# A change to a kernel

A Trainium2 kernel in Tile for eight cores. Each change is traced through the code before it is run; then its result is given, and at the end why.

## The inputs

From the reference program:

~~~python
kernel_name = 'mk_flamingo_gated_d1_seqx_r4_5069a5'
~~~

The reference program's inputs, by name, type and shape, before any split over the cores:

~~~text
x: bfloat16 [8, 512, 256]
ctx_1024: bfloat16 [8, 512, 256]
g_xattn: bfloat16 [1]
g_ffn: bfloat16 [1]
L0_xattn_Wq: bfloat16 [256, 256]
L0_xattn_Wkv: bfloat16 [32, 256]
L0_xattn_Wc: bfloat16 [256, 256]
L0_ffn_gate_w: bfloat16 [256, 8]
L0_ffn_w1: bfloat16 [8, 256, 1024]
L0_ffn_b1: bfloat16 [8, 1024]
L0_ffn_w2: bfloat16 [8, 1024, 256]
L0_ffn_b2: bfloat16 [8, 256]
~~~

## The kernel

This version passes the check below. Parts that the changes do not touch are left out, as marked.

~~~python
import contextlib
import concourse.bass as bass
import concourse.tile as tile
from concourse import mybir
from concourse.libnrt import PhysicalAddress
from concourse.replica_groups import get_dma_mask_from_physical, logical_to_physical_core_id
F32 = mybir.dt.float32
BF = mybir.dt.bfloat16
U32 = mybir.dt.uint32
AF = mybir.ActivationFunctionType
OP = mybir.AluOpType
AX = mybir.AxisListType
CAP = 96
GATHERED = (8, 4)
EPS = 1e-5
BANKS = {"L": 3, "S": 2, "O": 2, "V": 1, "E": 2}
def input_shard_spec():
    b = ("core_a", "core_b", "hbm")
    return {"x": (b, None, None), "ctx_1024": (b, None, None)}
def kernel(tc, ins, outs):
    nc = tc.nc
    out = outs[0]
    V, A, G, T, S = nc.vector, nc.scalar, nc.gpsimd, nc.tensor, nc.sync
    with (
        tc.sbuf_pool(name="cst", bufs=1) as cst,
        tc.sbuf_pool(name="wts", bufs=1) as wts,
        tc.sbuf_pool(name="act", bufs=1) as act,
        tc.sbuf_pool(name="wrk", bufs=4) as wrk,
        tc.sbuf_pool(name="exp", bufs=4) as exp,
        tc.sbuf_pool(name="lng", bufs=2) as lng,
        tc.sbuf_pool(name="min4", bufs=4) as min4,
        tc.psum_pool(name="ps", bufs=1) as ps,
        tc.tile_pool(name="dram", bufs=1, space=bass.MemoryType.DRAM) as dram,
        tc.manual_schedule(),
    ):
        def sb(shape, dt, name, pool=act, **k):
            return pool.tile(shape, dt, name=name, **k)
        phase = []
        def new_phase(name):
            if phase:
                phase.pop().close()
            st = contextlib.ExitStack()
            st.pool = st.enter_context(tc.psum_pool(name=name, bufs=1))
            phase.append(st)
        def pt(tag, shape, dt=F32, name=None):
            attention = tag == "S" and phase[0].pool.name == "psa"
            return (ps if tag in "OV" else phase[0].pool).tile(shape, dt, name=name or ("p" + tag), tag=tag,
                                                              bufs=1 if attention else BANKS[tag])
        new_phase("psp")
        x_sb = sb([128, 4, 256], BF, "x_sb")
        c_sb = sb([128, 4, 256], BF, "c_sb")
        wq = sb([128, 2, 256], BF, "wq")
        wkv = sb([32, 256], BF, "wkv")
        wc = sb([128, 2, 256], BF, "wc")
        gw = sb([128, 2, 8], BF, "gw")
        b1r = sb([64, 128], BF, "b1r")
        b2 = sb([8, 256], BF, "b2")
        gg = sb([128, 2], BF, "gg")
        tg = sb([128, 2], F32, "tg")
        tmp1 = sb([128, 1], F32, "tmp1")
        V.memset(tmp1[:], 0.0)
        cin = ins["ctx_1024"][0].rearrange("(p t) d -> p t d", t=4)
        S.dma_start(out=wq[:], in_=ins["L0_xattn_Wq"].rearrange("(k p) d -> p k d", p=128))
        A.dma_start(out=c_sb[:, 0:2, :], in_=cin[:, 0:2, :])
        S.dma_start(out=c_sb[:, 2:4, :], in_=cin[:, 2:4, :])
        A.dma_start(out=x_sb[:], in_=ins["x"][0].rearrange("(p t) d -> p t d", t=4))
        A.activation(tmp1[:], tmp1[:], AF.Exp)
        S.dma_start(out=wkv[:], in_=ins["L0_xattn_Wkv"][:, :])
        S.dma_start(out=wc[:], in_=ins["L0_xattn_Wc"].rearrange("(k p) d -> p k d", p=128))
        S.dma_start(out=gg[:, 0:1], in_=ins["g_xattn"][None, :].to_broadcast([128, 1]))
        S.dma_start(out=gg[:, 1:2], in_=ins["g_ffn"][None, :].to_broadcast([128, 1]))
        S.dma_start(out=gw[:], in_=ins["L0_ffn_gate_w"].rearrange("(k p) e -> p k e", p=128))
        S.dma_start(out=b1r[:], in_=ins["L0_ffn_b1"].rearrange("e (f p) -> (e f) p", p=128))
        S.dma_start(out=b2[:], in_=ins["L0_ffn_b2"][:, :])
        b2s = sb([CAP, 8, 256], BF, "b2s")
        S.dma_start(out=b2s[:], in_=ins["L0_ffn_b2"][None, :, :].to_broadcast([CAP, 8, 256]))
        w1s, w2s = [], []
        for e in range(8):
# ... lines 79 to 92 left out
        V.memset(mean[:], 1.0 / 256)
        G.affine_select(out=ident[:], in_=onesb[:], compare_op=OP.is_equal, fill=0.0, base=0,
                        pattern=[[-1, 128]], channel_multiplier=1)
        G.affine_select(out=tri0[:], in_=onesb[:], compare_op=OP.is_gt, fill=0.0, base=0,
                        pattern=[[1, 128]], channel_multiplier=-1)
        G.affine_select(out=tri[:], in_=tri0[:], compare_op=OP.not_equal, fill=-256.0, base=0,
                        pattern=[[-1, 128]], channel_multiplier=1)
        iota = sb([128, 256], BF, "iota", cst)
        G.iota(iota[:, 0:192], pattern=[[1, 192]], base=-256, channel_multiplier=0,
               allow_small_or_imprecise_dtypes=True)
        G.iota(iota[:, 192:256], pattern=[[1, 64]], base=-128, channel_multiplier=0,
               allow_small_or_imprecise_dtypes=True)
        iota8 = sb([128, 2, 2, 8], F32, "iota8", cst)
        G.iota(iota8[:], pattern=[[0, 4], [1, 8]], base=0, channel_multiplier=0,
               allow_small_or_imprecise_dtypes=True)
        base8 = sb([128, 2, 8], F32, "base8", cst)
        G.iota(base8[:], pattern=[[0, 2], [CAP, 8]], base=256, channel_multiplier=0,
               allow_small_or_imprecise_dtypes=True)
        hm = sb([128, 8], F32, "hm", cst)
        hmt = sb([128, 8], F32, "hmt", cst)
        G.affine_select(out=hmt[:], in_=onesf[:, 0:8], compare_op=OP.is_ge, fill=0.0, base=0,
                        pattern=[[-16, 8]], channel_multiplier=1)
        G.affine_select(out=hm[:], in_=hmt[:], compare_op=OP.is_ge, fill=0.0, base=15,
                        pattern=[[16, 8]], channel_multiplier=-1)
# ... lines 117 to 121 left out
        for hf in range(2):
# ... lines 123 to 126 left out
        def rstd_of(mv, n, name):
            rs = sb([128, n], F32, name + "rs")
            ve = sb([128, n], F32, name + "ve")
            G.tensor_scalar(ve[:], mv[:, :, 1], EPS, None, op0=OP.add)
            G.tensor_tensor(rs[:], ve[:], nhalf[:, 0:n], op=OP.pow)
            return rs
        def warm(tag, n):
            fill(pt(tag, [128, 512], name="warm"), n)
        def fill(bank, n):
            for i in range(n):
                T.matmul(bank[:], lhsT=onesb[:], rhs=onesb[:, None, :].to_broadcast([128, 4, 128]), start=True, stop=True)
# ... lines 138 to 144 left out
        for k in range(2):
            V.bn_aggr(mvqs[k][:], sts[k][:])
        for k in range(2):
            V.tensor_scalar(wqcs[k][:], wq[:, k, :], mvqs[k][:, 0:1], None, op0=OP.subtract)
        def transposes(src, tag):
            ps2 = [pt(tag, [128, 512], BF, name="tr") for d in range(2)]
            for d in range(2):
                for t in range(4):
                    T.transpose(ps2[d][:, t * 128:(t + 1) * 128], src[:, t, d * 128:(d + 1) * 128], ident[:])
            return ps2
        cT_ps = transposes(c_sb, "S")
        w_ps = pt("L", [128, 2, 288], BF, name="wkvq")
        for d in range(2):
            T.transpose(w_ps[:, d, 256:288], wkv[:, d * 128:(d + 1) * 128], ident[0:32, 0:32])
        for k in range(2):
            for d in range(2):
                T.transpose(w_ps[:, d, k * 128:(k + 1) * 128], wq[:, k, d * 128:(d + 1) * 128], ident[:])
        xr_ps = transposes(x_sb, "L")
        cTs = [sb([128, 512], BF, f"cT{d}") for d in range(2)]
        wqT = sb([128, 2, 256], BF, "wqT")
        wkvT = sb([128, 2, 144], BF, "wkvT")
        gks = [sb([128, 512], BF, f"gk{m}") for m in range(2)]
        xrs = [sb([128, 512], BF, f"xr{m}") for m in range(2)]
        g_ps = [pt("O", [128, 512]) for m in range(2)]
        mvs = [sb([128, 2, 2], F32, f"mv1_{hf}") for hf in range(2)]
        def stats1(t):
            st = sb([128, 6], F32, "st1", wrk)
            V.bn_stats(st[:], x_sb[:, t, :])
            V.bn_aggr(mvs[t // 2][:, t % 2, :], st[:])
        A.copy(cTs[0][:], cT_ps[0][:])
        V.tensor_copy(cTs[1][:], cT_ps[1][:])
        for m in range(2):
            for k in range(2):
                T.matmul(g_ps[m][:], lhsT=wqcs[k][:, m * 128:(m + 1) * 128], rhs=cTs[k][:], start=(k == 0), stop=(k == 1))
        A.copy(xrs[0][:], xr_ps[0][:])
        stats1(0)
        V.tensor_copy(xrs[1][:], xr_ps[1][:])
        stats1(1)
        A.copy(gks[0][:], g_ps[0][:])
        V.tensor_copy(gks[1][:], g_ps[1][:])
        stats1(2)
        A.copy(wkvT[:, :, 0:128].rearrange("p k (r i) -> p k r i", r=8),
               w_ps[:, :, None, 256:272].to_broadcast([128, 2, 8, 16]))
        A.copy(wkvT[:, :, 128:144], w_ps[:, :, 272:288])
        A.copy(wqT[:], w_ps[:, :, 0:256])
        rss = {}
        def rstd1(hf):
            rss[hf] = rstd_of(mvs[hf], 2, f"a{hf}")
# ... lines 193 to 199 left out
        def score(t, k):
            T.matmul(scs[t][:], lhsT=xrs[k][:, t * 128:(t + 1) * 128], rhs=gks[k][:], start=(k == 0), stop=(k == 1))
        def sign(t):
            V.tensor_reduce(nmxs[t][:], scs[t][:], axis=AX.X, op=OP.max, negate=(t < 3))
            if t == 3:
                V.tensor_scalar(sgns[t][:], scs[t][:], nmxs[t][:], 0.0, op0=OP.is_equal, op1=OP.add, accum_out=ssums[1][:])
                return
            A.activation(sgns[t][:], scs[t][:], AF.Sign, bias=nmxs[t][:], accum_out=ssums[t // 3][:, t % 3:t % 3 + 1])
        def tie(c):
            if c == 0:
                V.tensor_scalar(tiess[c][:], ssums[c][:], 512.0, None, op0=OP.add)
            with nc.allow_low_precision("0/1 row weights"):
                V.reciprocal(rws[c][:], (tiess if c == 0 else ssums)[c][:])
        kp = sb([128, 4, 128], BF, "kp")
        vp = sb([128, 4, 16], F32, "vp")
        kv_pss = []
        def kvproj(jj):
            kv_ps = pt("S", [128, 2, 256])
            for j in range(2):
                jb = jj * 2 + j
                for k in range(2):
                    T.matmul(kv_ps[:, j, 0:144], lhsT=cTs[k][:, jb * 128:(jb + 1) * 128], rhs=wkvT[:, k, :],
                             start=(j == 0 and k == 0), stop=(j == 1 and k == 1), skip_group_check=True)
            kv_pss.append(kv_ps)
        xhs = [sb([128, 2, 256], BF, f"xh{hf}") for hf in range(2)]
        def normx(t):
            hf, c = divmod(t, 2)
            V.tensor_scalar(xhs[hf][:, c, :], x_sb[:, t, :], mvs[hf][:, c, 0:1], rss[hf][:, c:c + 1],
                            op0=OP.subtract, op1=OP.mult)
        xTs = [sb([128, 2, 256], BF, f"xT{hf}") for hf in range(2)]
        qTs = [sb([128, 2, 256], BF, f"qT{hf}") for hf in range(2)]
        xTp = {}
        def xtrans(hf):
            xTp[hf] = pt("S", [128, 2, 2, 128], BF)
            for t in range(2):
                for d in range(2):
                    T.transpose(xTp[hf][:, d, t, :], xhs[hf][:, t, d * 128:(d + 1) * 128], ident[:])
        def qproj(hf):
            q_ps = pt("S", [128, 2, 256])
            for m in range(2):
                for k in range(2):
                    T.matmul(q_ps[:, m, :], lhsT=wqT[:, k, m * 128:(m + 1) * 128], rhs=xTs[hf][:, k, :],
                             start=(m == 0 and k == 0), stop=(m == 1 and k == 1), skip_group_check=True)
            if hf == 0:
                A.copy(qTs[hf][:], q_ps[:])
            else:
                V.tensor_copy(qTs[hf][:], q_ps[:])
        wcT = sb([128, 2, 256], BF, "wcT")
        b1T = sb([128, 64], F32, "b1T")
        gwc = sb([128, 2, 8], BF, "gwc")
        htg = sb([128, 2], F32, "htg")
        for t in range(4):
            for k in range(2):
                score(t, k)
            if t == 1:
                kvproj(0)
                kvproj(1)
        for jj in range(2):
            A.copy(kp[:, jj * 2:jj * 2 + 2, :], kv_pss[jj][:, :, 0:128])
            A.copy(vp[:, jj * 2:jj * 2 + 2, :], kv_pss[jj][:, :, 128:144])
        wcT_ps = pt("O", [128, 2, 256], BF)
        for k in range(2):
            for d in range(2):
                T.transpose(wcT_ps[:, d, k * 128:(k + 1) * 128], wc[:, k, d * 128:(d + 1) * 128], ident[:])
        b1_ps = pt("O", [128, 64], BF)
        T.transpose(b1_ps[:], b1r[:], ident[0:64, 0:64])
        warm("S", 7)
        for t in range(4):
            sign(t)
        A.activation(tg[:], gg[:], AF.Tanh)
        A.activation(wcT[:], wcT_ps[:], AF.Copy, scale=tg[:, 0:1])
        A.copy(b1T[:], b1_ps[:])
        tie(1)
        tie(0)
        normx(0)
        normx(1)
        cn_ps = pt("L", [128, 4])
        def counts(t):
            rw = rws[t // 3][:, t % 3:t % 3 + 1]
            if t < 3:
                T.matmul(cn_ps[:], lhsT=onesb[:], rhs=rw.to_broadcast([128, 4]), start=(t == 0), stop=False,
                         skip_group_check=True)
            for j in range(4):
                T.matmul(cn_ps[:, j:j + 1], lhsT=sgns[t][:, j * 128:(j + 1) * 128], rhs=rw,
                         start=False, stop=(j == 3 and t == 3), skip_group_check=True)
        for t in range(4):
            counts(t)
        xtrans(0)
# ... lines 288 to 304 left out
        for j in range(4):
            V.tensor_scalar(Ps[j][:], iota[:], rk[:, j:j + 1], None, op0=OP.is_equal)
        stats1(3)
        rstd1(1)
# ... lines 309 to 314 left out
        def kmask(r):
            a, b = 2 * r, 2 * r + 1
            V.tensor_scalar(ksts[r][:, 0:192], kTb[:, 0:192], hm[:, a:a + 1], None, op0=OP.mult)
            V.tensor_scalar(ksts[r][:, 192:384], kTb[:, 128:320], hm[:, b:b + 1], None, op0=OP.mult)
        V.tensor_copy(kTb[:, 0:192], kT_ps[:])
        A.activation(ksts[0][:, 192:256], kTb[:, 128:192], AF.Copy, scale=hm[:, 1:2])
        V.tensor_scalar(ksts[0][:, 0:192], kTb[:, 0:192], hm[:, 0:1], None, op0=OP.mult)
        V.tensor_copy(kTb[:, 192:320], kTb[:, 0:128])
        kmask(1)
        V.tensor_scalar(ksts[0][:, 256:384], kTb[:, 0:128], hm[:, 1:2], None, op0=OP.mult)
        kmask(2)
        kmask(3)
        vx = sb([128, 4, 17], BF, "vx")
        V.tensor_tensor(vx[:, :, 0:16], vp[:], cnt[:, :, None].to_broadcast([128, 4, 16]), op=OP.mult)
        V.tensor_copy(vx[:, :, 16], cnt[:])
        v0 = sb([128, 17], BF, "v0")
        def values():
            v_ps = pt("S", [128, 2, 17])
            for s in range(2):
                for j in range(4):
                    T.matmul(v_ps[:, s, :], lhsT=Ps[j][:, s * 128:(s + 1) * 128], rhs=vx[:, j, :],
                             start=(s == 0 and j == 0), stop=(s == 1 and j == 3), skip_group_check=True)
            V.tensor_copy(v0[:], v_ps[:, 0, :])
            V.tensor_copy(v1[0:64, 0:17], v_ps[0:64, 1, :])
            V.tensor_copy(v1[64:128, 17:34], v_ps[64:128, 1, :])
        def gates():
            gm_ps = pt("S", [128, 8])
            for k in range(2):
                T.matmul(gm_ps[:], lhsT=mean[:], rhs=gw[:, k, :], start=(k == 0), stop=(k == 1))
            V.tensor_tensor(gwc[:], gw[:], gm_ps[:, None, :].to_broadcast([128, 2, 8]), op=OP.subtract)
            V.tensor_scalar(htg[:, 0:1], tg[:, 1:2], 0.5, None, op0=OP.mult)
            V.tensor_scalar(htg[:, 1:2], tg[:, 1:2], -0.5, None, op0=OP.mult)
        o_bfs = [sb([128, 2, 2, 128], BF, f"o_bf{hf}") for hf in range(2)]
        oTs = [sb([128, 2, 2, 128], BF, f"oT{hf}") for hf in range(2)]
        opvs = {}
        exs = {}
        def qk(hf, kind, g):
            exs[hf, kind, g] = ex = sb([128, 2, 2, 256], BF, "ex", exp)
            if hf == g == 0 and kind == "A":
                lgs = [pt("OV"[r], [128, 2, 256], name="lg") for r in range(2)]
            else:
                lg = pt("E", [128, 2, 2, 256])
                lgs = [lg[:, r] for r in range(2)]
            for r in range(2):
                for j in range(2):
                    m = j if kind == "C" else "AB".index(kind)
                    keys = slice(256, 384) if kind == "C" else (slice(128, 256), slice(0, 128))[j]
                    T.matmul(lgs[r][:, j, :], lhsT=ksts[2 * g + r][:, keys], rhs=qTs[hf][:, m, :], start=(j == 0),
                             stop=(j == 1), skip_group_check=True)
            if hf == g == 0 and kind == "A":
                for r in range(2):
                    A.activation(ex[:, r], lgs[r][:], AF.Exp, scale=0.25)
            else:
                A.activation(ex[:], lg[:], AF.Exp, scale=0.25)
        def pv(hf, kind, g):
            if kind == "A" and g == 0:
                for m in range(2):
                    opvs[hf, m] = pt("VO"[m], [128, 2, 8, 17], name="opv")
            for r in (2 * g, 2 * g + 1):
                ex = exs[hf, kind, g][:, r - 2 * g]
                for t in range(2):
                    tt = slice(t * 128, (t + 1) * 128)
                    if kind == "C":
                        for m in range(2):
                            T.matmul(opvs[hf, m][:, t, 2 * r + 1, :], lhsT=ex[:, m, tt], rhs=v0[:], start=False,
                                     stop=(r == 3 and t == 1), skip_group_check=True)
                    else:
                        dst = opvs[hf, "AB".index(kind)][:, t, 2 * r:2 * r + 2, :]
                        T.matmul(dst, lhsT=ex[:, 0, tt], rhs=v1[:], start=(r == 0 and t == 0), stop=False,
                                 skip_group_check=True)
                        T.matmul(dst[:, 0, :], lhsT=ex[:, 1, tt], rhs=v0[:], start=False, stop=False,
                                 skip_group_check=True)
        def norm(hf, m):
            opv = opvs[hf, m]
            rec = sb([128, 2, 8], F32, "rec", wrk)
            V.reciprocal(rec[:], opv[:, :, :, 16])
            V.tensor_tensor(o_bfs[hf][:, m].rearrange("p t (h i) -> p t h i", h=8),
                            opv[:, :, :, 0:16], rec[:, :, :, None].to_broadcast([128, 2, 8, 16]), op=OP.mult)
        def otrans(hf):
            oT_ps = pt("S", [128, 2, 2, 128], BF)
            for m in range(2):
                for t in range(2):
                    T.transpose(oT_ps[:, m, t, :], o_bfs[hf][:, m, t, :], ident[:])
            V.tensor_copy(oTs[hf][:], oT_ps[:])
        accs = {}
        R = {}
        def outproj(hf, d):
            if d == 0:
                R[hf] = {"mv": [sb([128, 1, 2], F32, f"mv{hf}{t}") for t in range(2)], "rs": []}
                accs[hf] = pt("O" if hf < 2 else "V", [128, 2, 256], name=f"acc{hf}")
            for t in range(2):
                T.matmul(accs[hf][:, t, :], lhsT=oTs[hf][:, d, t, :], rhs=wcT[:, d, :], start=(d == 0 and t == 0),
                         stop=False, skip_group_check=True)
        def r_copy(hf):
            r = R[hf]
            r["xw"] = xw = sb([128, 2, 256], BF, f"xw{hf}")
            for t in range(2):
                V.tensor_tensor(xw[:, t, :], accs[hf][:, t, :], x_sb[:, hf % 2 * 2 + t, :], op=OP.add)
        def r_stats(hf, t):
            st = sb([128, 6], F32, "st2", wrk)
            V.bn_stats(st[:], R[hf]["xw"][:, t, :])
            V.bn_aggr(R[hf]["mv"][t][:, 0, :], st[:])
        def r_trans(hf):
            r = R[hf]
            r["x2T_ps"] = x2T_ps = pt("S", [128, 2, 2, 128], BF)
            for t in range(2):
                for d in range(2):
                    T.transpose(x2T_ps[:, d, t, :], r["xw"][:, t, d * 128:(d + 1) * 128], ident[:])
        def r_evac(hf):
            r = R[hf]
            r["x2T"] = x2T = sb([128, 2, 2, 128], BF, f"x2T{hf}")
            V.tensor_copy(x2T[:], r["x2T_ps"][:])
        def r_rstd(hf, t):
            R[hf]["rs"].append(rstd_of(R[hf]["mv"][t], 1, f"b{hf}{t}"))
# ... lines 429 to 444 left out
        def r_df(hf):
            r = R[hf]
            mx, eq = r["mx"], r["eq"]
            df0 = sb([128, 2], F32, f"df0{hf}")
            r["df"] = df = sb([128, 2], F32, f"df{hf}")
            G.tensor_tensor(df0[:], mx[:, :, 0], mx[:, :, 1], op=OP.subtract)
            G.tensor_tensor(eq[:, :, 1], r["Mb"][:], eq[:, :, 0], op=OP.subtract)
            for t in range(2):
                G.tensor_tensor(df[:, t:t + 1], df0[:, t:t + 1], r["rs"][t][:], op=OP.mult)
        def r_gate_exact(hf):
            r = R[hf]
# ... lines 456 to 468 left out
            r["eq"] = eq = sb([128, 2, 2, 8], BF, f"eq{hf}")
            V.tensor_tensor(eq[:], iota8[:], ix[:, :, 0:2, None].to_broadcast([128, 2, 2, 8]), op=OP.is_equal)
            r["Mb"] = Mb = sb([128, 2, 8], BF, f"Mb{hf}")
            V.tensor_tensor(Mb[:], eq[:, :, 0], eq[:, :, 1], op=OP.add)
            df = sb([128, 2], F32, f"df{hf}")
            for t in range(2):
                V.tensor_scalar(df[:, t:t + 1], mxs[t][:, 0:1], mxs[t][:, 1:2], r["rs"][t][:, 0:1],
                                op0=OP.subtract, op1=OP.mult)
            r["df"] = df
        def r_x2(hf, t):
            r = R[hf]
            if t == 0:
                r["x2"] = sb([128, 2, 256], BF, f"x2{hf}")
            x2 = r["x2"]
            if hf == 1:
                nb = sb([128, 1], F32, f"nb{hf}{t}")
                G.tensor_scalar(nb[:], r["mv"][t][:, :, 0], -1.0, None, op0=OP.mult)
                G.tensor_scalar(x2[:, t, :], r["xw"][:, t, :], nb[:], r["rs"][t][:], op0=OP.add, op1=OP.mult)
            else:
                V.tensor_scalar(x2[:, t, :], r["xw"][:, t, :], r["mv"][t][:, :, 0], r["rs"][t][:],
                                op0=OP.subtract, op1=OP.mult)
        def r_pos(hf):
            r = R[hf]
            pos_ps = pt("S", [128, 2, 8])
            T.matmul(pos_ps[:], lhsT=tri[:], rhs=r["Mb"][:], start=True, stop=False, skip_group_check=True)
            T.matmul(pos_ps[:, 1, :], lhsT=onesb[:], rhs=r["Mb"][:, 0, :], start=False, stop=True, skip_group_check=True)
            pos = sb([128, 2, 8], F32, f"pos{hf}")
            V.tensor_copy(pos[:], pos_ps[:])
            r["pos"] = pos
        def r_tanh(hf):
            r = R[hf]
            r["th"] = th = sb([128, 2], F32, f"th{hf}")
            A.activation(th[:], r["df"][:], AF.Tanh, scale=0.5)
            r["wt"] = wt = sb([128, 2, 2], F32, f"wt{hf}")
            A.activation(wt[:, :, 0], th[:], AF.Identity, bias=htg[:, 0:1], scale=htg[:, 0:1])
            A.activation(wt[:, :, 1], th[:], AF.Identity, bias=htg[:, 0:1], scale=htg[:, 1:2])
        def r_weights(hf):
            r = R[hf]
            wt = r["wt"]
            r["cw"] = cw = sb([128, 2, 2, 8], F32, f"cw{hf}")
            G.tensor_tensor(cw[:], r["eq"][:], wt[:, :, :, None].to_broadcast([128, 2, 2, 8]), op=OP.mult)
            cb = idcs[hf][:, 128:144].rearrange("p (t e) -> p t e", t=2)
            G.tensor_tensor(cb, cw[:, :, 0], cw[:, :, 1], op=OP.add)
        def r_rows(hf):
            r = R[hf]
            n = GATHERED[hf]
            s8 = sb([128, 2, 8], F32, f"s8{hf}")
            G.tensor_tensor(s8[:], R[hf]["pos"][:], base8[:], op=OP.add)
            r["sel"] = sel = sb([128, 2, 2, 8], F32, f"sel{hf}")
            for c in range(2):
                G.tensor_tensor(sel[:, :, c], r["eq"][:, :, c], s8[:], op=OP.mult)
            r["rows"] = rows = sb([128, 4], U32, f"rows{hf}")
            with nc.allow_low_precision("one nonzero integer of a row"):
                V.tensor_reduce(rows[:], sel[:, :, :, 0:n], axis=AX.X, op=OP.add)
            if n < 8:
                r["wr"] = sb([128, 4], F32, f"wr{hf}")
                V.tensor_reduce(r["wr"][:], r["cw"][:, :, :, 0:n], axis=AX.X, op=OP.add)
        def gather(hf, t):
            r = R[hf]
            for j in (2 * t, 2 * t + 1):
                r["yg", j] = sb([128, 256], BF, f"yg{hf}{j}")
                G.indirect_dma_start(out=r["yg", j][:], out_offset=None, in_=ydr[hf][:],
                                     in_offset=bass.IndirectOffsetOnAxis(ap=r["rows"][:, j:j + 1], axis=0))
        def weigh(hf, t):
            r = R[hf]
            w = r["wr"] if GATHERED[hf] < 8 else r["wt"][:].rearrange("p t c -> p (t c)")
            z0 = sb([128, 256], F32, "z0", lng)
            V.scalar_tensor_tensor(z0[:], r["yg", 2 * t][:], w[:, 2 * t:2 * t + 1], x_sb[:, 2 * hf + t, :], op0=OP.mult,
                                   op1=OP.add)
            z = sb([128, 256], F32, f"z{hf}{t}")
            V.scalar_tensor_tensor(z[:], r["yg", 2 * t + 1][:], w[:, 2 * t + 1:2 * t + 2], z0[:], op0=OP.mult, op1=OP.add)
            return z
        def r_bias1(hf):
            cT2_ps = pt("S", [8, 2, 128], BF)
            for t in range(2):
                T.transpose(cT2_ps[:, t, :], idcs[hf][:, 128 + 8 * t:136 + 8 * t], ident[:])
            R[hf]["cT2"] = cT2 = sb([8, 2, 128], BF, f"cT2{hf}")
            V.tensor_copy(cT2[:], cT2_ps[:])
        def r_bias2(hf):
            for t in range(2):
                T.matmul(accs[hf][:, t, :], lhsT=R[hf]["cT2"][:, t, :], rhs=b2[:], start=False, stop=False,
                         skip_group_check=True)
        xes, hs, pws, ys = {}, {}, {}, {}
        ydr = [dram.tile([GATHERED[hf] * CAP, 256], BF, name=f"ydr{hf}") for hf in range(2)]
        def gathered(i):
            return i % 8 < GATHERED[i // 8]
        Pes = {}
        def onehot(i):
            hf, e = divmod(i, 8)
            pos = R[hf]["pos"]
            Pes[i] = sb([128, 2, CAP], BF, "Pe", wrk)
            for t in range(2):
                V.tensor_scalar(Pes[i][:, t, :], iota[:, 0:CAP], pos[:, t, e:e + 1], None, op0=OP.is_equal)
        def dispatch(i):
            hf, e = divmod(i, 8)
            x2 = R[hf]["x2"]
            bank = pt("S", [128, 512])
            if i == 0:
                fill(bank, 1)
            xe_ps = bank[:, 0:2 * CAP].rearrange("p (d c) -> p d c", d=2)
            for d in range(2):
                for t in range(2):
                    T.matmul(xe_ps[:, d, :], lhsT=x2[:, t, d * 128:(d + 1) * 128], rhs=Pes[i][:, t, :],
                             start=(d == 0 and t == 0), stop=(d == 1 and t == 1), skip_group_check=True)
            xe = sb([128, 2, CAP], BF, "xe", wrk)
            V.tensor_copy(xe[:], xe_ps)
            xes[i] = xe
        def up(i, g):
            e = i % 8
            if g == 0:
                hs[i] = sb([128, 8, CAP], BF, "h", wrk)
            h = hs[i]
            bank = pt("L", [128, 512])
            h_ps = bank[:, 0:4 * CAP].rearrange("p (f c) -> p f c", f=4)
            for f4 in range(4):
                f = g * 4 + f4
                for k in range(2):
                    T.matmul(h_ps[:, f4, :], lhsT=w1s[e][:, k, f * 128:(f + 1) * 128], rhs=xes[i][:, k, :],
                             start=(f4 == 0 and k == 0), stop=(f4 == 3 and k == 1), skip_group_check=True)
            for f4 in range(4):
                f = g * 4 + f4
                A.activation(h[:, f, :], h_ps[:, f4, :], AF.Gelu, bias=b1T[:, e * 8 + f:e * 8 + f + 1])
        def slots(i):
            hf, e = divmod(i, 8)
            idc = idcs[hf]
            pT_ps = pt("S", [CAP, 264])
            T.matmul(pT_ps[:, 0:136], lhsT=Pes[i][:, 0, :], rhs=idc[:, 0:136], start=True, stop=False, skip_group_check=True)
            T.matmul(pT_ps[:, 128:264], lhsT=Pes[i][:, 1, :], rhs=idc[:, 136:272], start=False, stop=True, skip_group_check=True)
            pw = sb([CAP, 264], BF, "pw", wrk)
            ws = sb([CAP, 1], F32, "ws", wrk)
            V.tensor_copy(ws[:], pT_ps[:, 128 + e:129 + e])
            V.tensor_scalar(pw[:], pT_ps[:], ws[:, 0:1], None, op0=OP.mult)
            pws[i] = pw
        def down(i):
            e = i % 8
            y_ps = pt("V", [CAP, 256]) if i < 15 else pt("L", [CAP, 256])
            for f in range(8):
                T.matmul(y_ps[:], lhsT=hs[i][:, f, :], rhs=w2s[e][:, f, :], start=(f == 0), stop=(f == 7))
            y = sb([CAP, 256], BF, "y", wrk)
            if gathered(i):
                V.tensor_tensor(y[:], y_ps[:], b2s[:, e, :], op=OP.add)
                S.dma_start(out=ydr[i // 8][e * CAP:(e + 1) * CAP, :], in_=y[:])
                return
            V.tensor_tensor(y[:], y_ps[:], b2s[:, e, :], op=OP.add)
            ys[i] = y
        def combine(i, tiles=(0, 1)):
            hf, e = divmod(i, 8)
            acc = accs[hf]
            for t in tiles:
                T.matmul(acc[:, t, :], lhsT=pws[i][:, t * 136:t * 136 + 128], rhs=ys[i][:], start=False,
                         stop=(e == 7 and t == 1), skip_group_check=True)
        everys = [sb([128, 8, 256], BF, f"every{t}") for t in range(4)]
        out4 = out.rearrange("b (p t) d -> p b t d", t=4)
        mines = {}
        totals8 = []
        def mine(hf, t, source, z=None):
            mines[hf, t] = m = sb([128, 256], BF, "mine", min4)
            if z is None:
                V.tensor_copy(m[:], source[:, t, :])
            else:
                V.tensor_tensor(m[:], source[:, t, :], z[:], op=OP.add)
        def send(hf):
            for arm in tc.SwitchCoreId([mybir.EngineType.Pool]):
                rank = arm.logical % 8
                base = arm.logical - rank
                root = logical_to_physical_core_id(base, arm.node_id_4)
                pa = PhysicalAddress.from_phys(root, node_id=arm.node_id_4)
                masks = [get_dma_mask_from_physical(logical_to_physical_core_id(base + r, arm.node_id_4), root)
                         for r in range(8)]
                totals8.append(sum(bin(m).count("1") for m in masks))
                for t in range(2):
                    cc.remote_dma(everys[2 * hf + t][:, rank], mines[hf, t][:], remote_sem=cc.sems[2 * hf + t], pid=pa.pnc,
                                  routing_id=pa.rid, dma_engine_mask=masks[rank])
        def write(hf):
            with tc.If(pid == 0):
                for t in (2 * hf, 2 * hf + 1):
                    cc.wait_inc(cc.sems[t], totals8[-1], acquire=[everys[t][:]])
                    S.dma_start(out=out4[:, :, t, :], in_=everys[t][:])
# ... lines 647 to 649 left out
        vios = sb([128, 2, 12], BF, "vios")
        bad = sb([1, 1], mybir.dt.int32, "bad")
        kmax = sb([128, 1], F32, "kmax")
        qms = [sb([128, 2], F32, f"qm{hf}") for hf in range(2)]
        bprs = [sb([128, 2], BF, f"bpr{hf}") for hf in range(2)]
        def check_consts():
            G.tensor_copy(bd[:].rearrange("p (h i) -> p h i", h=8), hm[:, :, None].to_broadcast([128, 8, 16]))
            G.memset(thr[:, 0:2], 240.0)
            G.memset(thr[:, 2:10], CAP + 0.5)
            G.memset(thr[:, 10:11], 192.5)
        def check_bound(hf):
            if hf == 0:
                V.tensor_reduce(kmax[:], kTb[:, 0:192], axis=AX.X, op=OP.max, apply_absolute_value=True)
            V.tensor_reduce(qms[hf][:], qTs[hf][:], axis=AX.X, op=OP.max, apply_absolute_value=True)
            V.tensor_scalar(bprs[hf][:], qms[hf][:], kmax[:, 0:1], None, op0=OP.mult)
        def check_half(hf):
            c_ps = pt("S", [128, 11])
            T.matmul(c_ps[:, 0:2], lhsT=bd[:], rhs=bprs[hf][:], start=True, stop=False, skip_group_check=True)
            for t in range(2):
                T.matmul(c_ps[:, 2:10], lhsT=onesb[:], rhs=R[hf]["Mb"][:, t, :], start=False, stop=False, skip_group_check=True)
            for j in range(4):
                T.matmul(c_ps[:, 10:11], lhsT=onesb[:], rhs=mskb[:, j:j + 1], start=False, stop=(j == 3), skip_group_check=True)
            ct = sb([128, 1], F32, "ct", wrk)
            V.tensor_tensor(vios[:, hf, 0:11], c_ps[:], thr[:, 0:11], op=OP.is_gt)
            V.tensor_reduce(ct[:], c_ps[:, 2:10], axis=AX.X, op=OP.add)
            V.tensor_scalar(vios[:, hf, 11:12], ct[:], 512.5, None, op0=OP.is_gt)
        def check_all():
            v_ps = pt("S", [1, 24])
            T.matmul(v_ps[:], lhsT=onesb[:, 0:1], rhs=vios[:], start=True, stop=True)
            badf = sb([1, 1], F32, "badf")
            V.tensor_reduce(badf[:], v_ps[:], axis=AX.X, op=OP.max)
            V.tensor_scalar(bad[:], badf[:], 1.0, None, op0=OP.min)
        def long_way():
# ... lines 683 to 688 left out
            for j in range(4):
                mb = sb([128, 128], BF, "mb", lng)
                V.tensor_scalar(mb[:], onesb[:], mskf[:, j:j + 1], None, op0=OP.mult)
                T.matmul(nm_ps[:, j * 128:(j + 1) * 128], lhsT=mb[:], rhs=ident[:], start=(j == 0), stop=(j == 3),
                         skip_group_check=True)
            negm = sb([128, 512], F32, "negm")
            V.tensor_scalar(negm[:], nm_ps[:], 1.0, 1e30, op0=OP.subtract, op1=OP.mult)
            for hf in range(2):
                o_bfs.append(sb([128, 2, 2, 128], BF, f"o_long{hf}"))
                oTs.append(sb([128, 2, 2, 128], BF, f"oT_long{hf}"))
                idcs.append(sb([128, 272], BF, f"idc_long{hf}"))
            for h in range(8):
                kh = sb([128, 512], BF, "kh", lng)
                V.tensor_scalar(kh[:], k8[:], hm[:, h:h + 1], None, op0=OP.mult)
                for hf in range(2):
                    for m in range(2):
                        for t in range(2):
                            lg = pt("L", [128, 512])
                            T.matmul(lg[:], lhsT=qTs[hf][:, m, t * 128:(t + 1) * 128], rhs=kh[:], start=True, stop=True)
                            lm = sb([128, 512], F32, "lm", lng)
                            V.tensor_tensor(lm[:], lg[:], negm[:], op=OP.add)
                            nmx = sb([128, 1], F32, "lnmx", lng)
                            V.tensor_reduce(nmx[:], lm[:], axis=AX.X, op=OP.max, negate=True)
                            nm4 = sb([128, 1], F32, "lnm4", lng)
                            V.tensor_scalar(nm4[:], nmx[:], 0.25, None, op0=OP.mult)
                            p = sb([128, 512], BF, "lp", lng)
                            A.activation(p[:], lm[:], AF.Exp, scale=0.25, bias=nm4[:])
# ... lines 716 to 725 left out
                            V.tensor_scalar(o_bfs[2 + hf][:, m, t, h * 16:(h + 1) * 16], po[:, 0:16], rec[:, 0:1], None,
                                            op0=OP.mult)
            for hf in (2, 3):
                otrans(hf)
# ... lines 730 to 752 left out
                total = sb([128, 2, 256], F32, f"tot{hf}")
                V.tensor_tensor(total[:], accs[hf][:], x_sb[:, hf % 2 * 2:hf % 2 * 2 + 2, :], op=OP.add)
                for e in range(8):
                    h = sb([128, 8, 256], BF, "lh", lng, bufs=1)
# ... lines 757 to 762 left out
                    for t in range(2):
                        y_ps = pt("L", [128, 256])
                        for f in range(8):
                            T.matmul(y_ps[:], lhsT=h[:, f, t * 128:(t + 1) * 128], rhs=w2s[e][:, f, :],
                                     start=(f == 0), stop=(f == 7))
                        V.scalar_tensor_tensor(total[:, t, :], y_ps[:], cf[:, t, e:e + 1], total[:, t, :],
                                               op0=OP.mult, op1=OP.add)
                totals.append(total)
        def nothing():
            pass
        stack = contextlib.ExitStack()
# ... lines 774 to 777 left out
        def xq(hf):
            V.tensor_copy(xTs[hf][:], xTp[hf][:].rearrange("p d t c -> p d (t c)"))
        extras = {0: (nothing, lambda: (xtrans(1), xq(1))), 1: (nothing, lambda: (gates(), check_consts())),
                  2: (nothing, lambda: qproj(1)), 3: (nothing, lambda: check_bound(0)),
                  5: (nothing, lambda: (norm(0, 0), norm(0, 1))), 6: (nothing, lambda: (otrans(0), check_bound(1))),
                  7: (lambda: (outproj(0, 0), outproj(0, 1), r_copy(0)), lambda: (r_stats(0, 0), r_rstd(0, 0))),
                  8: (nothing, lambda: (r_trans(0), r_evac(0), r_stats(0, 1), r_rstd(0, 1))), 9: (nothing, nothing),
                  10: (nothing, lambda: r_gate(0)), 11: (lambda: (r_x2(0, 0), r_pos(0)), nothing)}
        normx(2)
        qk(*units[1])
        values()
        normx(3)
        for u in range(12):
            before, after = extras.get(u, (nothing, nothing))
            if u < 10 and u != 5:
                qk(*units[u + 2])
# ... lines 794 to 797 left out
            after()
        A.activation(tmp1[:], tmp1[:], AF.Gelu)
        onehot(0)
        r_x2(0, 1)
        onehot(1)
        r_df(0)
        new_phase("psf")
        dispatch(0)
        dispatch(1)
        norm(1, 0)
        zs = {}
        def z(hf, t):
            zs[hf, t] = weigh(hf, t)
        rest = {0: (nothing, nothing, lambda: norm(1, 1)),
                1: (nothing, nothing, lambda: (otrans(1), r_tanh(0), r_weights(0))),
                2: (nothing, lambda: (check_half(0), outproj(1, 0)), lambda: (outproj(1, 1), r_copy(1))),
                3: (nothing, lambda: (r_stats(1, 0), r_stats(1, 1), r_rstd(1, 0), r_rstd(1, 1)), nothing),
                4: (nothing, lambda: r_trans(1), lambda: (r_evac(1), r_x2(1, 0), r_x2(1, 1), r_rows(0))),
                5: (nothing, nothing, lambda: r_gate(1)),
                6: (nothing, lambda: (r_pos(1), r_df(1)), lambda: (onehot(8), check_half(1), r_tanh(1),
                                                                  r_weights(1))),
                7: (nothing, lambda: (onehot(9), check_all()), lambda: r_rows(1)),
                8: (nothing, nothing, lambda: (gather(0, 0), gather(0, 1))),
                12: (nothing, nothing, lambda: (gather(1, 0), z(0, 0))),
                13: (lambda: mine(0, 0, accs[0], zs[0, 0]), nothing, lambda: z(0, 1)),
                14: (lambda: (mine(0, 1, accs[0], zs[0, 1]), send(0), gather(1, 1), write(0)), nothing, nothing),
                15: (nothing, nothing, lambda: z(1, 0))}
        def items(a, b):
            for i in range(a, b):
                before, middle, after = rest.get(i, (nothing,) * 3)
                up(i, 0)
                up(i, 1)
                if i >= 2 and not gathered(i - 2):
                    combine(i - 2)
                before()
                if 0 < i < 15:
                    dispatch(i + 1)
                if i < 14 and (i + 2) % 8 not in (0, 1):
                    onehot(i + 2)
                middle()
                if not gathered(i):
                    slots(i)
                if i >= 1:
                    down(i - 1)
                after()
        items(0, 8)
        engines = [mybir.EngineType.PE, mybir.EngineType.Activation, mybir.EngineType.DVE, mybir.EngineType.Pool,
                   mybir.EngineType.SP]
        bad_r = nc.values_load(bad[0:1, 0:1], engines=engines, min_val=0, max_val=1)
        with tc.If(bad_r == 0, preferred_fallthrough_block=True) as cond:
            items(8, 16)
            down(15)
            combine(14)
            for t in range(2):
                combine(15, (t,))
                if t == 1:
                    z(1, 1)
                mine(1, t, accs[1], zs[1, t])
            send(1)
            write(1)
        with cond.Else():
            long_way()
            for hf in range(2):
                for t in range(2):
                    mine(hf, t, totals[hf])
                send(hf)
                write(hf)
        stack.close()
        phase.pop().close()
~~~

## The check

Each version is built for the chip and then run in the instruction-level simulator with its race detector on. The run must end, and the outputs must be finite and agree with the reference within bounds. A version can fail by a data race, a semaphore race, a deadlock, NaN or inf, wrong values, a read of memory that it has not written, or a refusal by the build. The simulator fills memory that was never written with NaN and refuses most reads of bytes that still belong to an earlier tile. Tile gives a tile its slot at its first write; tiles of one tag take their slots in the order in which the code first writes them, while other ready work may be reordered; a deadlock over slots is found when the kernel is built. The race detector takes semaphore waits and drains, with what follows from them, as order. Queue order serves between TensorE's matmuls and transposes, except in the row-tile case below; on another engine it does not order a compute instruction's write after an earlier compute instruction's read, whatever the distance. It also counts as data races, when nothing orders them, two engines on one PSUM bank and 32-partition quadrant, reads included; two matmuls from different row tiles of one tiling mode into one bank and quadrant; and two Pool instructions in which different Q7 cores both read or both write the same 16 partitions, the cores being counted from each operand's start partition. A wait on an engine's compute instruction covers its earlier compute instructions. Most reads of SBUF or PSUM bytes last written under another tensor's name are refused, padding included.

## Change 1, to the kernel above

~~~diff
--- before.py
+++ after.py
@@ -13,7 +13,7 @@
 CAP = 96
 GATHERED = (8, 4)
 EPS = 1e-5
-BANKS = {"L": 3, "S": 2, "O": 2, "V": 1, "E": 2}
+BANKS = {"L": 3, "S": 2, "O": 1, "A": 1, "V": 1, "E": 2}
 def input_shard_spec():
     b = ("core_a", "core_b", "hbm")
     return {"x": (b, None, None), "ctx_1024": (b, None, None)}
@@ -44,7 +44,7 @@
             phase.append(st)
         def pt(tag, shape, dt=F32, name=None):
             attention = tag == "S" and phase[0].pool.name == "psa"
-            return (ps if tag in "OV" else phase[0].pool).tile(shape, dt, name=name or ("p" + tag), tag=tag,
+            return (ps if tag in "OVA" else phase[0].pool).tile(shape, dt, name=name or ("p" + tag), tag=tag,
                                                               bufs=1 if attention else BANKS[tag])
         new_phase("psp")
         x_sb = sb([128, 4, 256], BF, "x_sb")
@@ -165,7 +165,7 @@
         wkvT = sb([128, 2, 144], BF, "wkvT")
         gks = [sb([128, 512], BF, f"gk{m}") for m in range(2)]
         xrs = [sb([128, 512], BF, f"xr{m}") for m in range(2)]
-        g_ps = [pt("O", [128, 512]) for m in range(2)]
+        g_ps = [pt("OA"[m], [128, 512]) for m in range(2)]
         mvs = [sb([128, 2, 2], F32, f"mv1_{hf}") for hf in range(2)]
         def stats1(t):
             st = sb([128, 6], F32, "st1", wrk)
@@ -261,7 +261,7 @@
         for k in range(2):
             for d in range(2):
                 T.transpose(wcT_ps[:, d, k * 128:(k + 1) * 128], wc[:, k, d * 128:(d + 1) * 128], ident[:])
-        b1_ps = pt("O", [128, 64], BF)
+        b1_ps = pt("A", [128, 64], BF)
         T.transpose(b1_ps[:], b1r[:], ident[0:64, 0:64])
         warm("S", 7)
         for t in range(4):
@@ -351,7 +351,7 @@
         def qk(hf, kind, g):
             exs[hf, kind, g] = ex = sb([128, 2, 2, 256], BF, "ex", exp)
             if hf == g == 0 and kind == "A":
-                lgs = [pt("OV"[r], [128, 2, 256], name="lg") for r in range(2)]
+                lgs = [pt("AV"[r], [128, 2, 256], name="lg") for r in range(2)]
             else:
                 lg = pt("E", [128, 2, 2, 256])
                 lgs = [lg[:, r] for r in range(2)]
@@ -401,7 +401,7 @@
         def outproj(hf, d):
             if d == 0:
                 R[hf] = {"mv": [sb([128, 1, 2], F32, f"mv{hf}{t}") for t in range(2)], "rs": []}
-                accs[hf] = pt("O" if hf < 2 else "V", [128, 2, 256], name=f"acc{hf}")
+                accs[hf] = pt("A", [128, 2, 256], name=f"acc{hf}")
             for t in range(2):
                 T.matmul(accs[hf][:, t, :], lhsT=oTs[hf][:, d, t, :], rhs=wcT[:, d, :], start=(d == 0 and t == 0),
                          stop=False, skip_group_check=True)
@@ -533,9 +533,12 @@
             r = R[hf]
             w = r["wr"] if GATHERED[hf] < 8 else r["wt"][:].rearrange("p t c -> p (t c)")
             z0 = sb([128, 256], F32, "z0", lng)
-            V.scalar_tensor_tensor(z0[:], r["yg", 2 * t][:], w[:, 2 * t:2 * t + 1], x_sb[:, 2 * hf + t, :], op0=OP.mult,
-                                   op1=OP.add)
-            z = sb([128, 256], F32, f"z{hf}{t}")
+            V.scalar_tensor_tensor(z0[:], r["yg", 2 * t][:], w[:, 2 * t:2 * t + 1], (x_sb[:, 2 + t, :] if hf else r["xw"][:, t, :]),
+                                   op0=OP.mult, op1=OP.add)
+            if hf == 0:
+                z = mines[hf, t] = sb([128, 256], BF, "mine", min4)
+            else:
+                z = sb([128, 256], F32, f"z{hf}{t}")
             V.scalar_tensor_tensor(z[:], r["yg", 2 * t + 1][:], w[:, 2 * t + 1:2 * t + 2], z0[:], op0=OP.mult, op1=OP.add)
             return z
         def r_bias1(hf):
@@ -548,7 +551,7 @@
             for t in range(2):
                 T.matmul(accs[hf][:, t, :], lhsT=R[hf]["cT2"][:, t, :], rhs=b2[:], start=False, stop=False,
                          skip_group_check=True)
-        xes, hs, pws, ys = {}, {}, {}, {}
+        xes, hs, pws, ys, mines = {}, {}, {}, {}, {}
         ydr = [dram.tile([GATHERED[hf] * CAP, 256], BF, name=f"ydr{hf}") for hf in range(2)]
         def gathered(i):
             return i % 8 < GATHERED[i // 8]
@@ -558,7 +561,8 @@
             pos = R[hf]["pos"]
             Pes[i] = sb([128, 2, CAP], BF, "Pe", wrk)
             for t in range(2):
-                V.tensor_scalar(Pes[i][:, t, :], iota[:, 0:CAP], pos[:, t, e:e + 1], None, op0=OP.is_equal)
+                (V if i in (0, 1, 2, 8, 9) else G).tensor_scalar(Pes[i][:, t, :], iota[:, 0:CAP], pos[:, t, e:e + 1], None,
+                                                                 op0=OP.is_equal)
         def dispatch(i):
             hf, e = divmod(i, 8)
             x2 = R[hf]["x2"]
@@ -601,7 +605,7 @@
             pws[i] = pw
         def down(i):
             e = i % 8
-            y_ps = pt("V", [CAP, 256]) if i < 15 else pt("L", [CAP, 256])
+            y_ps = pt("VO"[i % 2], [CAP, 256])
             for f in range(8):
                 T.matmul(y_ps[:], lhsT=hs[i][:, f, :], rhs=w2s[e][:, f, :], start=(f == 0), stop=(f == 7))
             y = sb([CAP, 256], BF, "y", wrk)
@@ -619,7 +623,6 @@
                          stop=(e == 7 and t == 1), skip_group_check=True)
         everys = [sb([128, 8, 256], BF, f"every{t}") for t in range(4)]
         out4 = out.rearrange("b (p t) d -> p b t d", t=4)
-        mines = {}
         totals8 = []
         def mine(hf, t, source, z=None):
             mines[hf, t] = m = sb([128, 256], BF, "mine", min4)
@@ -818,10 +821,9 @@
                                                                   r_weights(1))),
                 7: (nothing, lambda: (onehot(9), check_all()), lambda: r_rows(1)),
                 8: (nothing, nothing, lambda: (gather(0, 0), gather(0, 1))),
-                12: (nothing, nothing, lambda: (gather(1, 0), z(0, 0))),
-                13: (lambda: mine(0, 0, accs[0], zs[0, 0]), nothing, lambda: z(0, 1)),
-                14: (lambda: (mine(0, 1, accs[0], zs[0, 1]), send(0), gather(1, 1), write(0)), nothing, nothing),
-                15: (nothing, nothing, lambda: z(1, 0))}
+                11: (nothing, nothing, lambda: z(0, 0)),
+                12: (nothing, nothing, lambda: (z(0, 1), send(0), gather(1, 0), gather(1, 1), write(0))),
+                15: (nothing, lambda: z(1, 0), nothing)}
         def items(a, b):
             for i in range(a, b):
                 before, middle, after = rest.get(i, (nothing,) * 3)
@@ -834,9 +836,9 @@
                     dispatch(i + 1)
                 if i < 14 and (i + 2) % 8 not in (0, 1):
                     onehot(i + 2)
-                middle()
                 if not gathered(i):
                     slots(i)
+                middle()
                 if i >= 1:
                     down(i - 1)
                 after()
~~~

### Trace

1. Hunks in order.
 - `BANKS`: "O" goes 2→1 and "A" is new with 1; V, L, S, E keep their counts.
 - `pt`: "A" is served by the long-lived pool `ps`.
 - `g_ps`: m=0 in O, m=1 in A.
 - `b1_ps`: O→A.
 - `qk`: first logits go from O,V to A,V.
 - `outproj`: every `accs[hf]` is in A, instead of O for hf<2 and V for the long way.
 - `weigh`: for hf 0 it adds `xw` instead of `x_sb`, and the result is the bf16 "mine" tile, stored in `mines`.
 - `mines`: dict created earlier.
 - `onehot`: Pool for i outside 0, 1, 2, 8, 9.
 - `down`: V for even i, O for odd i, 15 included.
 - `rest`: z(0,0) after item 11; z(0,1), send(0), both gathers of half 1 and write(0) after item 12; z(1,0) in the middle of 15; the `mine(0,…)` calls go.
 - `items`: `middle()` follows `slots(i)`.

2. PSUM space. `ps` held O2+V1=3 banks and now holds O1+A1+V1=3. In "psa", S is 1 and E is 2 tiles of [128,2,2,256] fp32 (4 KiB, two banks), so 1+4+3=8. In "psf", L3+S2+3=8. The total fits.

3. Tag A, one slot, in code order: `g_ps[1]`, `b1_ps`, the first logits, `accs[0]`, `accs[1]`, then `accs[2]` and `accs[3]`. `g_ps[1]` ends at `V.tensor_copy(gks[1][:], g_ps[1][:])`, before the b1 transpose. `b1_ps` ends at `A.copy(b1T[:], b1_ps[:])`, ahead of any qk, which needs `ksts`. The logits end at their Exp, long before `outproj(0, 0)` at u=7.

4. Does `accs[0]` still have a reader when `outproj(1, 0)` first writes `accs[1]` in item 2? Its readers were `r_copy(0)`, `combine` for half 0 and `mine(0,…)`. `gathered(i)` is true for i=0..7 (`GATHERED[0]` is 8), so no combine of half 0 runs. `mine(0,…)` has left the fast path, and `r_bias2` is called from no printed line. `r_copy(0)` at u=7 is the last reader, so the slot is free by item 2.

5. Tag O, one slot: `g_ps[0]`, `wcT_ps`, `opvs[0,1]`, `opvs[1,1]`, then odd `y_ps`. `opvs[0,1]` is read by `norm(0, 1)` after u=5. The pv calls sit in omitted lines, but `opvs[hf,0]` has one V slot in both versions and is made in the same loop, for hf 0 with its norm in the same lambda, so there O meets V's existing constraint. `opvs[1,1]` ends at `norm(1, 1)` after item 0; `down(1)` runs in item 2. V: `opvs[1,0]` ends at `norm(1, 0)` before the items; `down(0)` runs in item 1. No slot cycle there.

6. Accumulation bits. `down` starts with `start=(f == 0)`, which clears its bank over three quadrants, and only the 96 written partitions are read. `accs[1]` starts at d=0,t=0 and clears bank A; t=1 then overwrites. `combine(12)` to `combine(15)` add to it, and nothing else uses A meanwhile. The Trainium skill says a first_mm clears only its own bank, so `y_ps` in V or O cannot disturb the sum.

7. Long way: `accs[2]` now wants A, while `accs[1]` was made before the If and is last read by `mine(1, 1, …)` inside the first arm. Could the Else arm find the slot held? In traced order that last reader precedes `cond.Else()`, and a release depends on accessors. "mine" shows slots changing hands across arms: four tiles in the If arm, four more in the Else arm, `bufs=4`. Those are made inside the arm, unlike `accs[1]`, so the parallel is incomplete. `accs[2]` to `accs[3]` had one V slot, so their mutual order is unchanged. Part of `long_way` is left out; no printed line shows a cycle, and this remains a residual risk.

8. Values of half 0. Before: accs + (x + weighted rows). Now `xw` = `accs[0][:, t]` + `x_sb[:, t]` from `r_copy(0)`, plus weighted rows. The x term is counted once, not twice, because the hf==0 arm of the conditional drops `x_sb`. The added cost is one bf16 rounding of `xw`; the output travels as bf16 anyway. `xw0` is a bufs=1 tile with a distinct name and no later writer, so its bytes are intact at item 11.

9. `mines[0, t]`: its first writer is now the second `scalar_tensor_tensor`, with bf16 output, SBUF operands all at partition 0. `send(0)` reads `mines[0,0]` and `mines[0,1]`, both written by then: z(0,0) after item 11, z(0,1) ahead of send in the same lambda. With half 1 that makes four tiles in four slots. Neither is rewritten while its remote DMA reads it.

10. Gathers. `ydr[1]` needs `down(8)` to `down(11)`; `down(11)` is in item 12 before `after()`, so `gather(1, 0)` and `gather(1, 1)` both follow the last row store. `rows` and `wr` of half 1 come from `r_rows(1)` after item 7. z(0,·) reads `yg` tiles issued after item 8, behind `down(7)`. z(1,0) at item 15 follows `gather(1, 0)`; z(1,1) precedes its `mine`. DMA completion is covered by Tile's dependencies on `ydr` and `yg`.

11. Pool order. Could onehot on Pool stall behind something that needs it? Item 8: gathers wait for the store of `down(7)`, already ahead on every queue; then onehot(11) in item 9 serves dispatch(11) in item 10. Item 12: onehot(14), then send(0), which needs z(0,1), then gathers needing `down(11)`; onehot(15) in item 13 serves dispatch(15) in item 14. No awaited item depends on a later Pool instruction. write(0) leaves SP waiting for the other cores, but the last `ydr` store, from `down(11)`, precedes it.

12. Pool operands: `iota[:, 0:CAP]` bf16, `pos` an fp32 [128,1] scalar, bf16 output, all SBUF and no PSUM. Pointer scalars on `G.tensor_scalar` already appear in `r_x2` for hf 1; whether `is_equal` is special on Pool the Trainium skill does not say. Everything starts at partition 0, so each Q7 core keeps its own 16 partitions, including the earlier `G.iota` write. Pe order is unchanged: four slots, Pe(14) replacing Pe(10) after dispatch(10).

13. `middle()` after `slots(i)`: slots run only for i=12..15, and the only middle there is z(1,0), which allocates no PSUM. For items 0..8 nothing is reordered.

14. Weighing: bank lifetimes, values, gathers and Pool order close. The riskiest new access is the first write of `accs[1]` into the slot of `accs[0]`; it closes at `r_copy(0)` with `gathered` true for all of half 0. The remaining doubt is A's reuse in the Else arm, a build-time deadlock if releases are not taken in traced order. The forecast is a pass.

Verdict before the run: it passes the check (chance of passing: 75 in 100).

### Result

The version deadlocked.

~~~text
concourse.bass_interp.DeadlockException: Deadlock detected!
Tile acc2_5537 (needed by I-5538, InstMatmult from kernel.py::406) is waiting for a slot of tag 'A' of pool 'ps' (bufs=1); all of that tag's slots are held by acc1_980.
If the tiles on a line above must be live at the same time, raise bufs= for their tag or give some of them another tag.
Core 0, ins I-5539, InstMatmult from kernel.py::406 deadlocked waiting for instruction I-5538, InstMatmult from kernel.py::406 to start in instruction I-5539
Core 0, ins I-5540, InstMatmult from kernel.py::406 deadlocked waiting for instruction I-5538, InstMatmult from kernel.py::406 to start in instruction I-5540
Core 0, ins I-5543, InstTensorTensor from kernel.py::412 deadlocked waiting for instruction I-5541, InstMatmult from kernel.py::406 to complete in instruction I-5543
Core 0, ins I-5543, InstTensorTensor from kernel.py::412 deadlocked waiting for instruction I-5540, InstMatmult from kernel.py::406 to complete in instruction I-5543
Core 0, ins I-5544, InstTensorTensor from kernel.py::412 deadlocked waiting for instruction I-5543, InstTensorTensor from kernel.py::412 to start in instruction I-5544
Core 0, ins I-5546, InstBNStats from kernel.py::415 deadlocked waiting for instruction I-5543,
~~~

## Trying a fix

Step 7, recalled in step 14, named this fault as its residual risk: `acc2_5537` needs tag A's one slot for matmul I-5538, while `acc1_980` holds it across the arms. The last line is cut. `outproj` set it off; hf 2 and 3 need V, as before.

~~~diff
--- before.py
+++ after.py
@@ -402,5 +402,5 @@
             if d == 0:
                 R[hf] = {"mv": [sb([128, 1, 2], F32, f"mv{hf}{t}") for t in range(2)], "rs": []}
-                accs[hf] = pt("A", [128, 2, 256], name=f"acc{hf}")
+                accs[hf] = pt("A" if hf < 2 else "V", [128, 2, 256], name=f"acc{hf}")
             for t in range(2):
                 T.matmul(accs[hf][:, t, :], lhsT=oTs[hf][:, d, t, :], rhs=wcT[:, d, :], start=(d == 0 and t == 0),
~~~

Before the If, V's last tile is the output of `down(6)`, already evacuated; `down(8)` to `down(14)` take and free V inside the first arm. So `accs[2]` finds V free, and `accs[3]` follows it as in the passing kernel. `ps` stays at three banks. Left-out lines of `long_way` met the same V tag before. A fault hidden so far could still sit in the Pool `is_equal` or the earlier send; a pass is likely. Chance of passing: 84 in 100.

The patched version passed the check.

The run confirms that moving `accs[2]` and `accs[3]` to V ends the deadlock and that the rest of change 1 passes with it; it was not run on a chip. The patch cures the fault and adds no order before the If. It gives up only A for the long way's accumulators. The forecast's "`down(8)` to `down(14)` take and free V" holds for even items only: `pt("VO"[i % 2], [CAP, 256])` gives the odd ones O. In the printed lines O also looks free for the long way, but part of `long_way` is left out.

## Why change 1 failed

The deciding rule is read from the message together with the code: a tile first written before the If and last used in one arm still holds its slot in the other, although that last use is written earlier. That the release comes no sooner because arms are scheduled as units is inferred. Before the change, `"O" if hf < 2 else "V"` kept the long way's accumulators off the tag of `accs[1]`.

On a chip. The build stops while the instructions are being ordered, so no program exists and nothing reaches a chip.

The trace in hindsight. Step 7 asked the right question, "Could the Else arm find the slot held?", and leaned on "In traced order that last reader precedes `cond.Else()`, and a release depends on accessors". It took for granted that, for a tile first written before the branch, a release inside one arm serves the other. The two arms are alternatives: when the Else arm runs, `mine(1, t, accs[1], zs[1, t])` has not run.

The step itself noted that the "mine" tiles are made inside the arms while `accs[1]` is made before them, then closed with "no printed line shows a cycle". The printed lines did show the clash: `BANKS` gives A one slot, `outproj(1, 0)` stands in item 2, and the If comes after `items(0, 8)`.

Step 3 listed `accs[1]` and `accs[2]` in one slot but gave no end of life for `accs[1]`. Step 14 named this doubt and still forecast a pass. It ranked another access as the riskiest, the reuse of the slot of `accs[0]` by `accs[1]`, which the patched version keeps and passes with. Step 4, which closed that access, is borne out.

To carry over. When a change merges pool tags, list each tile first written before an If and last used in one arm, and count its slot as taken throughout the other arm. A single-slot tag holding such a tile cannot serve a new tile there.
